# A change to a kernel

A Trainium2 kernel in Tile for eight cores. Each change is traced through the code before it is run; then its result is given, and at the end why.

## The inputs

From the reference program:

~~~python
kernel_name = 'mk_decoder_postln_d1_seqx_r4_3c0ffb'
~~~

The reference program's inputs, by name, type and shape, before any split over the cores:

~~~text
x: bfloat16 [16, 512, 256]
ctx_512: bfloat16 [16, 64, 128]
L0_attn_pre_norm_w: bfloat16 [256]
L0_attn_in_proj_w: bfloat16 [768, 256]
L0_attn_short_w: bfloat16 [768, 1, 3]
L0_attn_short_b: bfloat16 [768]
L0_attn_log_poles: bfloat16 [256, 16, 1]
L0_attn_residues: bfloat16 [256, 16]
L0_attn_D_skip: bfloat16 [256]
L0_attn_out_proj_w: bfloat16 [256, 256]
L0_attn_post_norm_w: bfloat16 [256]
L0_attn_l1_w: bfloat16 [672, 256]
L0_attn_l2_w: bfloat16 [672, 256]
L0_attn_l3_w: bfloat16 [256, 672]
L0_xattn_Wk: bfloat16 [256, 256]
L0_xattn_bk: bfloat16 [256]
L0_xattn_Wq: bfloat16 [256, 256]
L0_xattn_bq: bfloat16 [256]
L0_xattn_Wv: bfloat16 [256, 256]
L0_xattn_bv: bfloat16 [256]
L0_xattn_Wck: bfloat16 [128, 256]
L0_xattn_bck: bfloat16 [256]
L0_xattn_Wcq: bfloat16 [256, 256]
L0_xattn_bcq: bfloat16 [256]
L0_xattn_Wcv: bfloat16 [128, 256]
L0_xattn_bcv: bfloat16 [256]
L0_xattn_Wp: bfloat16 [256, 256]
L0_xattn_bp: bfloat16 [256]
L0_ffn_U1: bfloat16 [256, 64]
L0_ffn_V1: bfloat16 [64, 1024]
L0_ffn_b1: bfloat16 [1024]
L0_ffn_U2: bfloat16 [1024, 64]
L0_ffn_V2: bfloat16 [64, 256]
L0_ffn_b2: bfloat16 [256]
~~~

## The kernel

This version passes the check below.

~~~python
from contextlib import ExitStack
import concourse.bass as bass
import concourse.tile as tile
from concourse import mybir
from concourse.libnrt import (
    PhysicalAddress,
    get_dma_mask_from_physical,
    logical_to_physical_core_id,
)
BF = mybir.dt.bfloat16
F32 = mybir.dt.float32
I32 = mybir.dt.int32
ACTF = mybir.ActivationFunctionType
ALU = mybir.AluOpType
AX = mybir.AxisListType
POOL = mybir.EngineType.Pool
def input_shard_spec():
    ax = ("core_a", "core_b", "hbm")
    return {"x": (ax, None, None), "ctx_512": (ax, None, None)}
class Kern:
    def __init__(self, tc, ins, outs):
        self.tc, self.nc, self.ins, self.outs = tc, tc.nc, ins, outs
        self.ev = 0
    def order(self, cur, prev):
        if prev is not None:
            self.tc.add_manual_dep(
                cur.ins,
                prev.ins.name,
                mybir.DependencyInfo(mybir.DependencyClass.NoSync, mybir.DependencyReason.DATA),
                reason="psum bank group order",
            )
    def mm(self, chain, out, lhsT, rhs, start, stop, **kw):
        i = self.nc.tensor.matmul(out, lhsT=lhsT, rhs=rhs, start=start, stop=stop, **kw)
        self.order(i, chain[0])
        chain[0] = i
        return i
    def tr(self, chain, out, in_, ident):
        i = self.nc.tensor.transpose(out, in_, ident)
        self.order(i, chain[0])
        chain[0] = i
        return i
    def evict(self, out, in_, scale=None):
        nc = self.nc
        self.ev += 1
        if self.ev % 2:
            if scale is None:
                nc.vector.tensor_copy(out, in_)
            else:
                nc.vector.tensor_scalar(out, in_, scale, None, op0=ALU.mult)
        else:
            if scale is None:
                nc.scalar.copy(out, in_)
            else:
                nc.scalar.activation(out, in_, ACTF.Copy, scale=scale)
def kernel(tc, ins, outs):
    nc = tc.nc
    K = Kern(tc, ins, outs)
    order, mm, tr, evict = K.order, K.mm, K.tr, K.evict
    out = outs[0]
    V, A, P = nc.vector, nc.scalar, nc.gpsimd
    L = "L0_attn_"
    X = "L0_xattn_"
    Fp = "L0_ffn_"
    with ExitStack() as es:
        cst = es.enter_context(tc.tile_pool(name="cst", bufs=1))
        wk = es.enter_context(tc.tile_pool(name="wk", bufs=2))
        dram = es.enter_context(tc.tile_pool(name="dram", bufs=1, space=bass.MemoryType.DRAM))
        ps = es.enter_context(tc.tile_pool(name="ps", bufs=4, space=bass.MemoryType.PSUM))
        def C(shape, dt, name):
            return cst.tile(shape, dt, name=name)
        es1 = ExitStack()
        p1 = es1.enter_context(tc.tile_pool(name="p1", bufs=1))
        def C1(shape, dt, name, tag=None):
            return p1.tile(shape, dt, name=name, tag=tag or name)
        ident = C([128, 128], BF, "ident")
        P.memset(ident[:], 1.0)
        P.affine_select(out=ident[:], in_=ident[:], pattern=[[-1, 128]], compare_op=ALU.is_equal,
                        fill=0.0, base=0, channel_multiplier=1)
        pio = C([128, 1], I32, "pio")
        P.iota(pio[:], pattern=[[0, 1]], base=0, channel_multiplier=1)
        taui = C([128, 33], I32, "taui")
        P.iota(taui[:], pattern=[[1, 33]], base=0, channel_multiplier=0)
        nhalf = C([128, 8], F32, "nhalf")
        P.memset(nhalf[:], -0.5)
        zt = C1([32, 256], BF, "zt")
        P.memset(zt[:], 0.0)
        Tm = C1([128, 4, 32, 64], BF, "Tm")
        Bm = C1([128, 2, 32, 128], BF, "Bm")
        Cm = C1([128, 32, 4, 32], BF, "Cm")
        V.memset(Cm[:].rearrange("p b c e -> p (b c e)").bitcast(F32), 0.0)
        P.memset(Bm[:].rearrange("p a b c -> p (a b c)").bitcast(F32), 0.0)
        xs = [C([128, 4, 256], BF, f"x{b}") for b in range(2)]
        def load_x(b):
            nc.sync.dma_start(out=xs[b][:], in_=ins["x"][b].rearrange("(j p) c -> p j c", p=128))
        load_x(0)
        win = C1([128, 6, 256], BF, "win")
        nc.scalar.dma_start(out=win[:], in_=ins[L + "in_proj_w"].rearrange("(m p) c -> p m c", p=128))
        load_x(1)
        swr = C1([6, 384], BF, "swr")
        nc.sync.dma_start(out=swr[:], in_=ins[L + "short_w"].rearrange("(m p) o k -> m (p o k)", p=128))
        vrA = C1([8, 128], BF, "vrA")
        nc.sync.dma_start(out=vrA[0:6, :], in_=ins[L + "short_b"].rearrange("(m p) -> m p", p=128))
        nc.sync.dma_start(out=vrA[6:8, :], in_=ins[L + "pre_norm_w"].rearrange("(m p) -> m p", p=128))
        lp = C([128, 2, 16], BF, "lp")
        nc.sync.dma_start(out=lp[:], in_=ins[L + "log_poles"].rearrange("(h p) s o -> p h (s o)", p=128))
        rs = C([128, 2, 16], BF, "rs")
        nc.sync.dma_start(out=rs[:], in_=ins[L + "residues"].rearrange("(h p) s -> p h s", p=128))
        lpB = C1([128, 2, 512], BF, "lpB")
        lpv = ins[L + "log_poles"].rearrange("(h q d) s o -> q h (d s o)", q=4, d=32)
        rB = C1([128, 2, 512], BF, "rB")
        rv = ins[L + "residues"].rearrange("(h q d) s -> q h (d s)", q=4, d=32)
        for q in range(4):
            nc.sync.dma_start(out=lpB[32 * q : 32 * q + 32], in_=lpv[q].unsqueeze(0).broadcast_to([32, 2, 512]))
        for q in range(4):
            nc.sync.dma_start(out=rB[32 * q : 32 * q + 32], in_=rv[q].unsqueeze(0).broadcast_to([32, 2, 512]))
        vrB = C1([24, 128], BF, "vrB")
        rows = [(0, 2, L + "post_norm_w"), (2, 2, L + "D_skip"), (4, 2, X + "bq"), (6, 2, X + "bk"), (8, 2, X + "bcq"),
                (10, 2, X + "bck"), (12, 8, Fp + "b1"), (20, 2, X + "bv"), (22, 2, X + "bcv")]
        for i, (o, n, name) in enumerate(rows):
            nc.sync.dma_start(out=vrB[o : o + n, :], in_=ins[name].rearrange("(m p) -> m p", p=128))
        wout = C1([128, 2, 256], BF, "wout")
        nc.sync.dma_start(out=wout[:], in_=ins[L + "out_proj_w"].rearrange("(m p) c -> p m c", p=128))
        w12 = []
        for i, n in enumerate(("l1_w", "l2_w")):
            t = C1([112, 6, 256], BF, n)
            nc.sync.dma_start(out=t[:], in_=ins[L + n].rearrange("(m p) c -> p m c", p=112))
            w12.append(t)
        w3 = C1([128, 2, 672], BF, "w3")
        nc.sync.dma_start(out=w3[:], in_=ins[L + "l3_w"].rearrange("(m p) f -> p m f", p=128))
        W = {}
        for n in ("Wq", "Wk", "Wv", "Wcq", "Wp"):
            t = C([128, 2, 256], BF, n)
            nc.sync.dma_start(out=t[:], in_=ins[X + n].rearrange("(k p) c -> p k c", p=128))
            W[n] = t
        for n in ("Wck", "Wcv"):
            t = C([128, 256], BF, n)
            nc.sync.dma_start(out=t[:], in_=ins[X + n][:, :])
            W[n] = t
        ctx = C([128, 128], BF, "ctx")
        nc.sync.dma_start(out=ctx[:], in_=ins["ctx_512"].rearrange("b t c -> (b t) c"))
        U1 = C([128, 2, 64], BF, "U1")
        nc.sync.dma_start(out=U1[:], in_=ins[Fp + "U1"].rearrange("(k p) r -> p k r", p=128))
        V1 = C([64, 1024], BF, "V1")
        nc.sync.dma_start(out=V1[:], in_=ins[Fp + "V1"][:, :])
        U2 = C([128, 8, 64], BF, "U2")
        nc.sync.dma_start(out=U2[:], in_=ins[Fp + "U2"].rearrange("(k p) r -> p k r", p=128))
        V2 = C([64, 256], BF, "V2")
        nc.sync.dma_start(out=V2[:], in_=ins[Fp + "V2"][:, :])
        bpB = C([128, 256], BF, "bpB")
        nc.sync.dma_start(out=bpB[:], in_=ins[X + "bp"].rearrange("(o c) -> o c", o=1).broadcast_to([128, 256]))
        b2B = C([128, 256], BF, "b2B")
        nc.sync.dma_start(out=b2B[:], in_=ins[Fp + "b2"].rearrange("(o c) -> o c", o=1).broadcast_to([128, 256]))
        pti = C([128, 3], I32, "pti")
        V.tensor_scalar(pti[:, 0:1], pio[:], 31, None, op0=ALU.bitwise_and)
        V.tensor_scalar(pti[:, 1:2], pio[:], 4, 1, op0=ALU.logical_shift_right, op1=ALU.bitwise_and)
        V.tensor_scalar(pti[:, 2:3], pio[:], 4, 7, op0=ALU.logical_shift_right, op1=ALU.bitwise_and)
        ptf = C([128, 3], F32, "ptf")
        V.tensor_copy(ptf[:], pti[:])
        t31 = C([128, 1], F32, "t31")
        V.tensor_scalar(t31[:], ptf[:, 0:1], -1.0, 31.0, op0=ALU.mult, op1=ALU.add)
        hm = C([128, 2], F32, "hm")
        V.tensor_scalar(hm[:, 0:1], ptf[:, 1:2], -1.0, 1.0, op0=ALU.mult, op1=ALU.add)
        V.tensor_copy(hm[:, 1:2], ptf[:, 1:2])
        hmask = C([128, 8], F32, "hmask")
        for i in range(8):
            V.tensor_scalar(hmask[:, i : i + 1], ptf[:, 2:3], float(i), None, op0=ALU.is_equal)
        tau = C([128, 33], F32, "tau")
        V.tensor_scalar(tau[:], taui[:], -1.0, 32.0, op0=ALU.mult, op1=ALU.add)
        def rsqrt(dst, src, mul, eps, n):
            t = wk.tile([128, 4], F32, tag="rsq", name="rsq", bufs=4)
            V.tensor_scalar(t[:, :n], src, mul, eps, op0=ALU.mult, op1=ALU.add)
            P.tensor_tensor(dst, t[:, :n], nhalf[:, :n], op=ALU.pow)
        ptv = ps.tile([128, 26], BF, tag="mm", name="ptv")
        ch = [None]
        for k in range(3):
            tr(ch, ptv[:, 6 * k : 6 * k + 6], swr[:].rearrange("m (p k) -> m k p", k=3)[:, k, :], ident[0:6, 0:6])
        tr(ch, ptv[:, 18:26], vrA[:], ident[0:8, 0:8])
        vA = C([128, 26], F32, "vA")
        V.tensor_copy(vA[:], ptv[:])
        prew = vA[:, 24:26]
        def sw(k, m):
            return vA[:, 6 * k + m : 6 * k + m + 1]
        def sb(m):
            return vA[:, 18 + m : 19 + m]
        xnT = C1([128, 2, 2, 514], BF, "xnT")
        V.memset(xnT[:, :, :, 0:2], 0.0)
        for b in range(2):
            rstd = wk.tile([128, 4], F32, tag="rstd", name="rstd")
            ss = wk.tile([128, 4], F32, tag="ss", name="ss")
            junk = wk.tile([128, 256], BF, tag="junk", name="junk")
            for j in range(4):
                if j < 2:
                    A.activation(junk[:], xs[b][:, j, :], ACTF.Square, accum_out=ss[:, j : j + 1])
                else:
                    st = wk.tile([128, 6], F32, tag="st", name="st", bufs=4)
                    mv = wk.tile([128, 2], F32, tag="mv1", name="mv", bufs=4)
                    V.bn_stats(st[:], xs[b][:, j, :])
                    V.bn_aggr(mv[:], st[:])
                    m2 = wk.tile([128, 1], F32, tag="m2", name="m2", bufs=4)
                    V.tensor_tensor(m2[:], mv[:, 0:1], mv[:, 0:1], op=ALU.mult)
                    V.tensor_scalar(ss[:, j : j + 1], m2[:], mv[:, 1:2], 256.0, op0=ALU.add, op1=ALU.mult)
            rsqrt(rstd[:], ss[:], 1.0 / 256, 1e-6, 4)
            xn = wk.tile([128, 4, 256], BF, tag="xn", name="xn")
            for j in range(4):
                xlast = V.tensor_scalar(xn[:, j, :], xs[b][:, j, :], rstd[:, j : j + 1], None, op0=ALU.mult)
            pt = ps.tile([128, 2, 512], BF, tag="mm", name="pt")
            ch = [None]
            for k in range(2):
                for j in range(4):
                    tr(ch, pt[:, k, 128 * j : 128 * j + 128], xn[:, j, 128 * k : 128 * k + 128], ident[:])
            for k in range(2):
                evict(xnT[:, k, b, 2:514], pt[:, k, :])
        diag = C1([128, 2, 3, 128], BF, "diag")
        inT3 = C1([128, 2, 2, 384], BF, "inT3")
        for m in range(2):
            for k in range(3):
                V.tensor_scalar(diag[:, m, k, :], ident[:], sw(k, 4 + m), None, op0=ALU.mult)
            for k in range(2):
                pt = ps.tile([128, 384], F32, tag="mm", name="ptw")
                mm([None], pt[:], win[:, 4 + m, 128 * k : 128 * k + 128], diag[:, m].rearrange("p a b -> p (a b)"), True, True)
                evict(inT3[:, k, m, :], pt[:], scale=prew[:, k : k + 1])
        inT = C1([128, 2, 512], BF, "inT")
        for k in range(2):
            pt = ps.tile([128, 512], BF, tag="mm", name="ptw")
            ch = [None]
            for m in range(4):
                tr(ch, pt[:, 128 * m : 128 * m + 128], win[:, m, 128 * k : 128 * k + 128], ident[:])
            evict(inT[:, k, :], pt[:], scale=prew[:, k : k + 1])
        ptb = ps.tile([128, 24], BF, tag="mm", name="ptb")
        tr([None], ptb[:], vrB[:], ident[0:24, 0:24])
        vB = C([128, 24], F32, "vB")
        V.tensor_copy(vB[:], ptb[:])
        postw = vB[:, 0:2]
        P.memset(Tm[:].rearrange("p a b c -> p (a b c)").bitcast(F32), 0.0)
        lpf = C1([128, 2, 16], F32, "lpf")
        V.tensor_copy(lpf[:], lp[:])
        rsf = C1([128, 2, 16], F32, "rsf")
        V.tensor_copy(rsf[:], rs[:])
        E1 = C1([128, 2, 32, 16], F32, "E1")
        for h in range(2):
            P.tensor_tensor(E1[:, h], lpf[:, h, :].unsqueeze(1).broadcast_to([128, 32, 16]),
                            tau[:, 1:33].unsqueeze(2).broadcast_to([128, 32, 16]), op=ALU.mult)
        A.activation(E1[:], E1[:], ACTF.Exp)
        hh = C1([128, 2, 32], F32, "hh")
        for h in range(2):
            i = V.tensor_tensor(E1[:, h], E1[:, h], rsf[:, h, :].unsqueeze(1).broadcast_to([128, 32, 16]), op=ALU.mult)
            order(i, xlast)
            V.tensor_reduce(hh[:, h, :], E1[:, h], axis=AX.X, op=ALU.add)
        V.tensor_tensor(hh[:, :, 31], hh[:, :, 31], vB[:, 2:4], op=ALU.add)
        hb = C1([128, 64], BF, "hb")
        V.tensor_copy(hb[:], hh[:].rearrange("p a b -> p (a b)"))
        hT = C1([128, 64], BF, "hT")
        V.transpose(hT[:], hb[:])
        HP = dram.tile([4, 64, 64], BF, name="HP")
        nc.scalar.dma_start(out=HP[:, 32:64, :].rearrange("q a b -> a q b"), in_=zt[:].rearrange("a (q b) -> a q b", q=4))
        for q in range(4):
            (nc.sync, nc.scalar)[q % 2].dma_start(out=HP[q, 0:32, :], in_=hT[32 * q : 32 * q + 32, :])
        hp0 = HP[:]
        for q in range(4):
            src = bass.AP(tensor=hp0.tensor, offset=hp0.offset + q * 4096, ap=[[64, 32], [1, 2048]])
            (nc.sync, nc.scalar)[q % 2].dma_start(out=Tm[32 * q : 32 * q + 32, q, :, :].rearrange("p a b -> p (a b)"), in_=src)
        Bd = C1([128, 2, 32, 16], BF, "Bd")
        Bdf = Bd[:].rearrange("p a b c -> p (a b c)")
        A.activation(Bdf, lpB[:].rearrange("p a b -> p (a b)"), ACTF.Exp, scale=t31[:, 0:1])
        V.tensor_tensor(Bdf, Bdf, rB[:].rearrange("p a b -> p (a b)"), op=ALU.mult)
        for q in range(4):
            for h in range(2):
                P.tensor_copy(Bm[32 * q : 32 * q + 32, h, :, 32 * q + 16 * h : 32 * q + 16 * h + 16],
                              Bd[32 * q : 32 * q + 32, h])
        lp2 = C([128, 32], F32, "lp2")
        V.transpose(lp2[:], lpf[:].rearrange("p a b -> p (a b)"))
        EC = C1([128, 32, 32], F32, "EC")
        P.tensor_tensor(EC[:], lp2[:].unsqueeze(2).broadcast_to([128, 32, 32]),
                        tau[:, 0:32].unsqueeze(1).broadcast_to([128, 32, 32]), op=ALU.mult)
        Cd = C1([128, 32, 32], BF, "Cd")
        A.activation(Cd[:], EC[:], ACTF.Exp)
        for q in range(4):
            (V, P)[q % 2].tensor_copy(Cm[32 * q : 32 * q + 32, :, q, :], Cd[32 * q : 32 * q + 32])
        pd = C([128, 32], F32, "pd")
        A.activation(pd[:], lp2[:], ACTF.Exp, scale=32.0)
        dec = C1([128, 32, 2, 16], F32, "dec")
        P.tensor_copy(dec[:].rearrange("p d b c -> p d (b c)"), pd[:].unsqueeze(2).broadcast_to([128, 32, 32]))
        P.memset(dec[:, :, :, 0], 0.0)
        x2s = C1([128, 2, 2, 512], BF, "x2s")
        U = C1([128, 2, 32, 2, 16], BF, "U")
        def proj1(m, b):
            pz = ps.tile([128, 512], F32, tag="mm", name="pz")
            ch = [None]
            for k in range(2):
                mm(ch, pz[:], inT[:, k, 128 * m : 128 * m + 128], xnT[:, k, b, 2:514], k == 0, k == 1)
            return pz
        for b in range(2):
            for h in range(2):
                pz = ps.tile([128, 512], F32, tag="mm", name="pz")
                ch = [None]
                for k in range(2):
                    for t in range(3):
                        mm(ch, pz[:], inT3[:, k, h, 128 * t : 128 * t + 128], xnT[:, k, b, t : t + 512],
                           k == 0 and t == 0, k == 1 and t == 2)
                v = wk.tile([128, 512], BF, tag="v", name="v")
                A.activation(v[:], pz[:], ACTF.Identity, bias=sb(4 + h))
                m = 2 + h
                pz = proj1(m, b)
                a = wk.tile([128, 512], BF, tag="xv", name="a")
                A.activation(a[:], pz[:], ACTF.Identity, scale=sw(2, m), bias=sb(m))
                for k in (1, 0):
                    s = 2 - k
                    V.scalar_tensor_tensor(a[:, s:512], pz[:, 0 : 512 - s], sw(k, m), a[:, s:512], op0=ALU.mult, op1=ALU.add)
                V.tensor_tensor(a[:], a[:], v[:], op=ALU.mult)
                V.transpose(U[:, h, :, b, :].rearrange("p d c -> p c d"), a[:].rearrange("p (c t) -> p c t", t=32))
        for b in range(2):
            for h in range(2):
                pz = proj1(h, b)
                t2 = x2s[:, h, b, :]
                A.activation(t2, pz[:], ACTF.Identity, scale=sw(2, h), bias=sb(h))
                for k in (1, 0):
                    s = 2 - k
                    tk = wk.tile([128, 512], BF, tag="tk", name="tk", bufs=4)
                    A.activation(tk[:], pz[:], ACTF.Copy, scale=sw(k, h))
                    P.tensor_tensor(t2[:, s:512], t2[:, s:512], tk[:, 0 : 512 - s], op=ALU.add)
        SB = C1([128, 32, 2, 16], BF, "SB")
        SBm = [C1([128, 32, 2, 16], BF, f"SBm{h}") for h in range(2)]
        for d0 in range(2):
            pS = ps.tile([128, 16, 32], F32, tag="mm", name="pS")
            ch = [None]
            for d in range(16):
                for h in range(2):
                    mm(ch, pS[:, d, :], Bm[:, h, 16 * d0 + d, :],
                       U[:, h, 16 * d0 + d].rearrange("p b c -> p (b c)"), h == 0, h == 1)
            dsl = slice(16 * d0, 16 * d0 + 16)
            V.tensor_tensor_scan(SB[:, dsl].rearrange("p d b c -> p (d b c)"),
                                 dec[:, dsl].rearrange("p d b c -> p (d b c)"),
                                 pS[:].rearrange("p d n -> p (d n)"), 0.0, op0=ALU.mult, op1=ALU.add)
            for h in range(2):
                V.tensor_scalar(SBm[h][:, dsl], SB[:, dsl], hm[:, h : h + 1], None, op0=ALU.mult)
        yT = C([128, 2, 2, 512], BF, "yT")
        for h in range(2):
            pY = ps.tile([128, 32, 2, 16], F32, tag="big", name="pY", bufs=2)
            ch = [None]
            for d in range(32):
                mm(ch, pY[:, d].rearrange("p b c -> p (b c)"), Tm[:].rearrange("p q t g -> p (q t) g")[:, :, h * 32 + d],
                   U[:, h, d].rearrange("p b c -> p (b c)"), d % 16 == 0, False, skip_group_check=True)
            for d in range(32):
                mm(ch, pY[:, d, :, 1:16], Cm[:, d].rearrange("p q t -> p (q t)"), SBm[h][:, d, :, 0:15],
                   False, True, skip_group_check=True)
            for b in range(2):
                yc = wk.tile([128, 512], F32, tag="yc", name="yc")
                V.transpose(yc[:].rearrange("p (c t) -> p c t", t=32), pY[:, :, b, :].rearrange("p d c -> p c d"))
                (V, P)[b].tensor_tensor(yT[:, h, b, :].rearrange("p (c t) -> p c t", t=32), yc[:].rearrange("p (c t) -> p c t", t=32)[:, :, ::-1],
                                x2s[:, h, b, :].rearrange("p (c t) -> p c t", t=32), op=ALU.mult)
        outT = C([128, 2, 256], BF, "outT")
        pt = ps.tile([128, 2, 256], BF, tag="mm", name="ptw")
        ch = [None]
        for m in range(2):
            for k in range(2):
                tr(ch, pt[:, k, 128 * m : 128 * m + 128], wout[:, m, 128 * k : 128 * k + 128], ident[:])
        evict(outT[:], pt[:])
        lT = []
        for i in range(2):
            t = C([128, 2, 672], BF, f"lT{i}")
            for k in range(2):
                pt = ps.tile([128, 672], BF, tag="mm", name="ptw")
                ch = [None]
                for m in range(6):
                    tr(ch, pt[:, 112 * m : 112 * m + 112], w12[i][:, m, 128 * k : 128 * k + 128], ident[0:112, 0:112])
                evict(t[:, k, :], pt[:], scale=postw[:, k : k + 1])
            lT.append(t)
        l3T = C([112, 6, 256], BF, "l3T")
        for f0 in range(2):
            pt = ps.tile([112, 3, 256], BF, tag="mm", name="ptw")
            ch = [None]
            for f in range(3):
                for m in range(2):
                    tr(ch, pt[:, f, 128 * m : 128 * m + 128],
                       w3[:, m, 112 * (3 * f0 + f) : 112 * (3 * f0 + f) + 112], ident[:])
            evict(l3T[:, 3 * f0 : 3 * f0 + 3, :], pt[:])
        es1.close()
        at = es.enter_context(tc.tile_pool(name="at", bufs=2, reuse_waits="tile"))
        fin = C([128, 2, 4, 256], BF, "fin")
        every = C([128, 8, 2, 4, 256], BF, "every")
        Vaug = C([128, 2, 4, 16, 17], BF, "Vaug")
        P.memset(Vaug[:, :, :, :, 16:17], 1.0)
        ctxT = C([128, 2, 2, 64], BF, "ctxT")
        kcm = C([128, 2, 2, 4, 2, 64], BF, "kcm")
        Vc = C([128, 2, 8, 34], BF, "Vc")
        row0 = C([128, 256], BF, "row0")
        def cross_kv():
            pt = ps.tile([128, 128], BF, tag="mm", name="ptw")
            tr([None], pt[:], ctx[:], ident[:])
            for r in range(2):
                evict(ctxT[:, :, r, :], pt[:].rearrange("p (b t) -> p b t", b=2))
            for g in range(2):
                pk = ps.tile([128, 2, 64], F32, tag="mm", name="pk")
                mm([None], pk[:].rearrange("p b t -> p (b t)"), W["Wck"][:, 128 * g : 128 * g + 128],
                   ctxT[:, :, 0, :], True, True)
                kf = wk.tile([128, 2, 64], BF, tag="kf", name="kf")
                V.tensor_scalar(kf[:], pk[:], vB[:, 10 + g : 11 + g], None, op0=ALU.add)
                for i in range(8):
                    V.tensor_scalar(kcm[:, :, g, i // 2, i % 2, :], kf[:], hmask[:, i : i + 1], None, op0=ALU.mult)
            P.memset(Vc[:], 0.0)
            P.memset(Vc[0:64, :, :, 16:17], 1.0)
            P.memset(Vc[64:128, :, :, 33:34], 1.0)
            for b in range(2):
                pv = ps.tile([128, 8, 2, 16], F32, tag="mm", name="pvc")
                mm([None], pv[:].rearrange("p a e d -> p (a e d)"), ctxT[:, b].rearrange("p r t -> p (r t)"),
                   W["Wcv"][:], True, True)
                V.tensor_copy(Vc[0:64, b, :, 0:16], pv[0:64, :, 0, :])
                A.copy(Vc[64:128, b, :, 17:33], pv[64:128, :, 1, :])
            bvs = C([128, 2], F32, "bvs")
            V.tensor_tensor(bvs[:], vB[:, 20:22], vB[:, 22:24], op=ALU.add)
            bvr = C([128, 2, 128], BF, "bvr")
            V.tensor_copy(bvr[:], bvs[:].unsqueeze(2).broadcast_to([128, 2, 128]))
            pb = ps.tile([128, 256], F32, tag="mm", name="pb")
            ch = [None]
            for k in range(2):
                mm(ch, pb[:], bvr[:, k, :], W["Wp"][:, k, :], k == 0, k == 1)
            V.tensor_tensor(row0[:], pb[:], bpB[:], op=ALU.add)
        def layer_norm(pr, dst):
            mv = wk.tile([128, 2, 2], F32, tag="mv", name="mv", bufs=4)
            for i in range(2):
                st = wk.tile([128, 6], F32, tag="st", name="st", bufs=4)
                V.bn_stats(st[:], pr[:, i, :])
                V.bn_aggr(mv[:, i, :], st[:])
            rstd = wk.tile([128, 2], F32, tag="lrstd", name="lrstd", bufs=4)
            rsqrt(rstd[:], mv[:, :, 1], 1.0, 1e-5, 2)
            for i in range(2):
                V.tensor_scalar(dst[:, i, :], pr[:, i, :], mv[:, i, 0:1], rstd[:, i : i + 1],
                                op0=ALU.subtract, op1=ALU.mult)
        def transposed(src, name):
            t = at.tile([128, 2, 512], BF, tag="aT", name=name, bufs=2)
            pt = ps.tile([128, 2, 512], BF, tag="mm", name="pt")
            ch = [None]
            for k in range(2):
                for j in range(4):
                    tr(ch, pt[:, k, 128 * j : 128 * j + 128], src[:, j, 128 * k : 128 * k + 128], ident[:])
            evict(t[:, 0, :], pt[:, 0, :])
            evict(t[:, 1, :], pt[:, 1, :])
            return t
        x1s = []
        achain = [None]
        def actf(*args, **kw):
            i = A.activation(*args, **kw)
            order(i, achain[0])
            achain[0] = i
        def mlp_stage(b):
            y = at.tile([128, 4, 256], BF, tag="y", name="y")
            sxy = at.tile([128, 4, 256], BF, tag="sxy", name="sxy")
            ss = wk.tile([128, 4], F32, tag="ss", name="ss")
            for jp in range(2):
                po = ps.tile([128, 2, 256], F32, tag="mm", name="po")
                ch = [None]
                for i in range(2):
                    j = 2 * jp + i
                    for k in range(2):
                        mm(ch, po[:, i, :], yT[:, k, b, 128 * j : 128 * j + 128], outT[:, k, :], k == 0, False)
                    mm(ch, po[:, i, :], ident[:], xs[b][:, j, :], False, True)
                junk = wk.tile([128, 256], BF, tag="junk", name="junk")
                for i in range(2):
                    A.activation(junk[:], po[:, i, :], ACTF.Square, accum_out=ss[:, 2 * jp + i : 2 * jp + i + 1])
                V.tensor_copy(y[:, 2 * jp : 2 * jp + 2, :], po[:])
                P.tensor_tensor(sxy[:, 2 * jp : 2 * jp + 2, :], y[:, 2 * jp : 2 * jp + 2, :], xs[b][:, 2 * jp : 2 * jp + 2, :], op=ALU.add)
            rstd = wk.tile([128, 4], F32, tag="rstd", name="rstd")
            rsqrt(rstd[:], ss[:], 1.0 / 256, 1e-6, 4)
            zm = wk.tile([128, 4, 256], BF, tag="xn", name="zm")
            for j in range(4):
                V.tensor_scalar(zm[:, j, :], y[:, j, :], rstd[:, j : j + 1], None, op0=ALU.mult)
            zT = transposed(zm, "zT")
            yield
            gm = at.tile([112, 6, 512], BF, tag="gm", name="gm", bufs=1)
            for f in range(6):
                p12 = []
                for i in range(2):
                    pl = ps.tile([112, 512], F32, tag="mm", name="pl")
                    ch = [None]
                    for k in range(2):
                        mm(ch, pl[:], lT[i][:, k, 112 * f : 112 * f + 112], zT[:, k, :], k == 0, k == 1)
                    p12.append(pl)
                ge = at.tile([112, 512], BF, tag="ge", name="ge")
                actf(ge[:], p12[0][:], ACTF.Gelu_apprx_tanh)
                V.tensor_tensor(gm[:, f, :], p12[1][:], ge[:], op=ALU.mult)
            yield
            x1 = C([128, 4, 256], BF, f"x1_{b}")
            x1r = C([128, 4, 256], BF, f"x1r_{b}")
            for jp in range(2):
                pr = ps.tile([128, 2, 256], F32, tag="mm", name="pr")
                ch = [None]
                for i in range(2):
                    j = 2 * jp + i
                    for f in range(6):
                        mm(ch, pr[:, i, :], gm[:, f, 128 * j : 128 * j + 128], l3T[:, f, :], f == 0, False)
                    mm(ch, pr[:, i, :], ident[:], sxy[:, j, :], False, True)
                layer_norm(pr, x1[:, 2 * jp : 2 * jp + 2, :])
                P.tensor_tensor(x1r[:, 2 * jp : 2 * jp + 2, :], x1[:, 2 * jp : 2 * jp + 2, :],
                                row0[:].unsqueeze(1).broadcast_to([128, 2, 256]), op=ALU.add)
            x1s.append((x1, x1r))
            yield
        def attn_stage(b):
            x1 = x1s[b][0]
            xT = transposed(x1, "x1T")
            qT = at.tile([128, 2, 512], BF, tag="qT", name="qT")
            cqT = at.tile([128, 2, 512], BF, tag="cqT", name="cqT")
            km = [at.tile([128, 8, 512], BF, tag="km", name="km", bufs=3) for _ in range(2)]
            for g in range(2):
                for nm, dst, bo in (("Wq", qT, 4), ("Wcq", cqT, 8)):
                    pq = ps.tile([128, 512], F32, tag="mm", name="pq")
                    ch = [None]
                    for k in range(2):
                        mm(ch, pq[:], W[nm][:, k, 128 * g : 128 * g + 128], xT[:, k, :], k == 0, k == 1)
                    V.tensor_scalar(dst[:, g, :], pq[:], vB[:, bo + g : bo + g + 1], None, op0=ALU.add)
                pq = ps.tile([128, 512], F32, tag="mm", name="pq")
                ch = [None]
                for k in range(2):
                    mm(ch, pq[:], W["Wk"][:, k, 128 * g : 128 * g + 128], xT[:, k, :], k == 0, k == 1)
                kk = at.tile([128, 512], BF, tag="kk", name="kk")
                V.tensor_scalar(kk[:], pq[:], vB[:, 6 + g : 7 + g], None, op0=ALU.add)
                for i in range(8):
                    V.tensor_scalar(km[g][:, i, :], kk[:], hmask[:, i : i + 1], None, op0=ALU.mult)
            for jp in range(2):
                pv = ps.tile([128, 2, 256], F32, tag="mm", name="pvv")
                ch = [None]
                for i in range(2):
                    j = 2 * jp + i
                    for k in range(2):
                        mm(ch, pv[:, i, :], xT[:, k, 128 * j : 128 * j + 128], W["Wv"][:, k, :], k == 0, k == 1)
                V.tensor_copy(Vaug[:, b, 2 * jp : 2 * jp + 2, :, 0:16],
                              pv[:].rearrange("p i (h d) -> p i h d", d=16))
            ys = at.tile([128, 4, 16, 16], BF, tag="ys", name="ys")
            yc = at.tile([128, 4, 16, 16], BF, tag="ycr", name="ycr")
            yield
            def normalise(po, dst, hq):
                R = wk.tile([128, 4, 4], F32, tag="R", name="R", bufs=4)
                V.reciprocal(R[:], po[:, :, :, 16])
                V.tensor_tensor(dst[:, :, 4 * hq : 4 * hq + 4, :], po[:, :, :, 0:16],
                                R[:].unsqueeze(3).broadcast_to([128, 4, 4, 16]), op=ALU.mult)
            pts = {}
            pos = {}
            def exp_unit(hq, pieces, key):
                S = ps.tile([128, 1024], F32, tag="big", name="S", bufs=2)
                ch = [None]
                for (h, kt, off, n) in pieces:
                    mm(ch, S[:, off : off + n], km[hq // 2][:, h % 8, 128 * kt : 128 * kt + 128],
                       qT[:, hq // 2, 128 * kt : 512], True, True)
                PT = at.tile([128, 1024], BF, tag="PT", name="PT", bufs=8)
                actf(PT[:], S[:], ACTF.Exp, scale=0.25)
                for (h, kt, off, n) in pieces:
                    pts[h, kt] = (PT, off)
                if key == "B":
                    for o in (0, 512):
                        v = PT[:, o : o + 512].rearrange("p (a t) -> p a t", t=128)[:, 0:4:3, :]
                        P.affine_select(out=v, in_=v, pattern=[[0, 2], [1, 128]],
                                        compare_op=ALU.is_ge, fill=0.0, base=0, channel_multiplier=-1)
                else:
                    n = 2 if key == "A" else 4
                    v = PT[:].rearrange("p (a t) -> p a t", a=n)[:, :, 0:128]
                    P.affine_select(out=v, in_=v, pattern=[[0, n], [1, 128]],
                                    compare_op=ALU.is_ge, fill=0.0, base=0, channel_multiplier=-1)
            def unit_a(hq, p):
                h0, h1 = 4 * hq + 2 * p, 4 * hq + 2 * p + 1
                exp_unit(hq, [(h0, 0, 0, 512), (h1, 0, 512, 512)], "A")
            def unit_b(hq, p):
                h0, h1 = 4 * hq + 2 * p, 4 * hq + 2 * p + 1
                exp_unit(hq, [(h0, 1, 0, 384), (h0, 3, 384, 128), (h1, 1, 512, 384), (h1, 3, 896, 128)], "B")
            def unit_c(hq):
                exp_unit(hq, [(4 * hq + i, 2, 256 * i, 256) for i in range(4)], "C")
            def unit_x(hq):
                S = ps.tile([128, 1024], F32, tag="big", name="S", bufs=2)
                ch = [None]
                for p in range(2):
                    j = (2 * hq + p) % 4
                    mm(ch, S[:, 512 * p : 512 * p + 512], kcm[:, b, hq // 2, j].rearrange("p e t -> p (e t)"),
                       cqT[:, hq // 2, :], True, True)
                PT = at.tile([128, 1024], BF, tag="PT", name="PT", bufs=8)
                actf(PT[:], S[:], ACTF.Exp, scale=0.25)
                pts["x", hq] = PT
            def pv_pair(hq, p):
                if p == 0:
                    pos[hq] = (ps.tile([128, 4, 4, 17], F32, tag="mm", name="po"), [None])
                po, ch = pos[hq]
                for i in (2 * p, 2 * p + 1):
                    h = 4 * hq + i
                    for qt in range(4):
                        for kt in range(qt + 1):
                            PT, off = pts[h, kt]
                            o = off + 128 * (qt - kt)
                            mm(ch, po[:, qt, i, :], PT[:, o : o + 128], Vaug[:, b, kt, h, :], kt == 0, kt == qt)
                if p == 1:
                    normalise(po, ys, hq)
            def pv_x(hq):
                PT = pts["x", hq]
                po = ps.tile([128, 4, 4, 17], F32, tag="mm", name="po")
                ch = [None]
                for p in range(2):
                    for qt in range(4):
                        mm(ch, po[:, qt, 2 * p : 2 * p + 2, :], PT[:, 512 * p + 128 * qt : 512 * p + 128 * qt + 128],
                           Vc[:, b, 2 * hq + p, :], True, True)
                normalise(po, yc, hq)
            for hq in range(4):
                unit_c(hq)
                if hq:
                    pv_pair(hq - 1, 1)
                unit_a(hq, 0)
                if hq:
                    pv_x(hq - 1)
                unit_b(hq, 0)
                yield
                unit_a(hq, 1)
                pv_pair(hq, 0)
                unit_b(hq, 1)
                unit_x(hq)
                yield
            pv_pair(3, 1)
            pv_x(3)
            yield
            yaT = at.tile([128, 2, 512], BF, tag="aT", name="yaT", bufs=2)
            for g in range(2):
                pt = ps.tile([128, 512], F32, tag="mm", name="pya")
                ch = [None]
                for qt in range(4):
                    for i, s in enumerate((ys, yc)):
                        mm(ch, pt[:, 128 * qt : 128 * qt + 128],
                           s[:, qt, 8 * g : 8 * g + 8, :].rearrange("p h d -> p (h d)"), ident[:], i == 0, i == 1)
                evict(yaT[:, g, :], pt[:])
            yield yaT
        def tail_stage(b, yaT):
            x1r = x1s[b][1]
            x2r = at.tile([128, 4, 256], BF, tag="x2r", name="x2r")
            x2 = at.tile([128, 4, 256], BF, tag="x2", name="x2")
            for jp in range(2):
                pr = ps.tile([128, 2, 256], F32, tag="mm", name="pr")
                ch = [None]
                for i in range(2):
                    j = 2 * jp + i
                    for k in range(2):
                        mm(ch, pr[:, i, :], yaT[:, k, 128 * j : 128 * j + 128], W["Wp"][:, k, :], k == 0, False)
                    mm(ch, pr[:, i, :], ident[:], x1r[:, j, :], False, True)
                layer_norm(pr, x2[:, 2 * jp : 2 * jp + 2, :])
                P.tensor_tensor(x2r[:, 2 * jp : 2 * jp + 2, :], x2[:, 2 * jp : 2 * jp + 2, :],
                                b2B[:].unsqueeze(1).broadcast_to([128, 2, 256]), op=ALU.add)
            xT = transposed(x2, "x2T")
            pp = ps.tile([64, 512], F32, tag="mm", name="pp")
            ch = [None]
            for k in range(2):
                mm(ch, pp[:], U1[:, k, :], xT[:, k, :], k == 0, k == 1)
            pT = wk.tile([64, 512], BF, tag="pT", name="pT")
            evict(pT[:], pp[:])
            ht = at.tile([128, 8, 512], BF, tag="ht", name="ht", bufs=1)
            for f in range(8):
                ph = ps.tile([128, 512], F32, tag="mm", name="ph")
                mm([None], ph[:], V1[:, 128 * f : 128 * f + 128], pT[:], True, True)
                actf(ht[:, f, :], ph[:], ACTF.Gelu_apprx_tanh, bias=vB[:, 12 + f : 13 + f])
            pq = ps.tile([64, 512], F32, tag="mm", name="pqq")
            ch = [None]
            for f in range(8):
                mm(ch, pq[:], U2[:, f, :], ht[:, f, :], f == 0, f == 7)
            qT = wk.tile([64, 512], BF, tag="qq", name="qq")
            evict(qT[:], pq[:])
            for jp in range(2):
                pr = ps.tile([128, 2, 256], F32, tag="mm", name="pr")
                ch = [None]
                for i in range(2):
                    j = 2 * jp + i
                    mm(ch, pr[:, i, :], qT[:, 128 * j : 128 * j + 128], V2[:], True, False)
                    mm(ch, pr[:, i, :], ident[:], x2r[:, j, :], False, True)
                layer_norm(pr, fin[:, b, 2 * jp : 2 * jp + 2, :])
        def exchange(b, cc):
            recv = cc.sems[b]
            for arm in tc.SwitchCoreId([POOL], n=128):
                rank = arm.logical % 8
                dst = logical_to_physical_core_id(arm.logical - rank, arm.node_id_4, trn_type="TRN2")
                pa = PhysicalAddress.from_phys(dst)
                mask = get_dma_mask_from_physical(int(arm) % 128, dst)
                cc.remote_dma(every[:, rank, b].rearrange("p j c -> p (j c)"),
                              fin[:, b].rearrange("p j c -> p (j c)"),
                              remote_sem=recv, pid=pa.pnc, routing_id=pa.rid, dma_engine_mask=mask)
                if rank == 0:
                    cc.wait_inc(recv, 4 * 16 + 4 * 8, acquire=[every[:, :, b]])
            ov = out.rearrange("(r b) (j p) c -> b r p j c", r=8, b=2, p=128)
            for r in range(8):
                nc.sync.dma_start(out=ov[b, r], in_=every[:, r, b])
        def run(g, n):
            r = None
            for _ in range(n):
                r = next(g)
            return r
        m0, m1 = mlp_stage(0), mlp_stage(1)
        run(m0, 1)
        run(m1, 1)
        cross_kv()
        run(m0, 2)
        run(m1, 1)
        a0, a1 = attn_stage(0), attn_stage(1)
        run(a0, 1)
        run(m1, 1)
        run(a0, 2)
        for r in range(8):
            P.memset(every[:, r].rearrange("p b j c -> p (b j c)").bitcast(F32), 0.0)
        run(a0, 4)
        run(a1, 1)
        run(a0, 3)
        run(a1, 3)
        ya0 = run(a0, 1)
        tail_stage(0, ya0)
        run(a1, 6)
        ya1 = run(a1, 1)
        with tc.collective(replica_groups=[list(range(8))], shared_outs=[every[:]], sems=2) as cc:
            exchange(0, cc)
            tail_stage(1, ya1)
            exchange(1, cc)
~~~

## The check

Each version is built for the chip and then run in the instruction-level simulator with its race detector on. The run must end, and the outputs must be finite and agree with the reference within bounds. A version can fail by a data race, a semaphore race, a deadlock, NaN or inf, wrong values, a read of memory that it has not written, or a refusal by the build. The simulator fills memory that was never written with NaN and refuses most reads of bytes that still belong to an earlier tile. Tile gives a tile its slot at its first write; tiles of one tag take their slots in the order in which the code first writes them, while other ready work may be reordered; a deadlock over slots is found when the kernel is built.

## Change 1, to the kernel above

~~~diff
--- before.py
+++ after.py
@@ -169,7 +169,7 @@
         def rsqrt(dst, src, mul, eps, n):
             t = wk.tile([128, 4], F32, tag="rsq", name="rsq", bufs=4)
             V.tensor_scalar(t[:, :n], src, mul, eps, op0=ALU.mult, op1=ALU.add)
-            P.tensor_tensor(dst, t[:, :n], nhalf[:, :n], op=ALU.pow)
+            return P.tensor_tensor(dst, t[:, :n], nhalf[:, :n], op=ALU.pow)
         ptv = ps.tile([128, 26], BF, tag="mm", name="ptv")
         ch = [None]
         for k in range(3):
@@ -231,15 +231,15 @@
         vB = C([128, 24], F32, "vB")
         V.tensor_copy(vB[:], ptb[:])
         postw = vB[:, 0:2]
-        P.memset(Tm[:].rearrange("p a b c -> p (a b c)").bitcast(F32), 0.0)
         lpf = C1([128, 2, 16], F32, "lpf")
         V.tensor_copy(lpf[:], lp[:])
         rsf = C1([128, 2, 16], F32, "rsf")
         V.tensor_copy(rsf[:], rs[:])
         E1 = C1([128, 2, 32, 16], F32, "E1")
         for h in range(2):
-            P.tensor_tensor(E1[:, h], lpf[:, h, :].unsqueeze(1).broadcast_to([128, 32, 16]),
-                            tau[:, 1:33].unsqueeze(2).broadcast_to([128, 32, 16]), op=ALU.mult)
+            plast = P.tensor_tensor(E1[:, h], lpf[:, h, :].unsqueeze(1).broadcast_to([128, 32, 16]),
+                                    tau[:, 1:33].unsqueeze(2).broadcast_to([128, 32, 16]), op=ALU.mult)
+        order(P.memset(Tm[:].rearrange("p a b c -> p (a b c)").bitcast(F32), 0.0), plast)
         A.activation(E1[:], E1[:], ACTF.Exp)
         hh = C1([128, 2, 32], F32, "hh")
         for h in range(2):
@@ -346,7 +346,7 @@
             for b in range(2):
                 yc = wk.tile([128, 512], F32, tag="yc", name="yc")
                 V.transpose(yc[:].rearrange("p (c t) -> p c t", t=32), pY[:, :, b, :].rearrange("p d c -> p c d"))
-                (V, P)[b].tensor_tensor(yT[:, h, b, :].rearrange("p (c t) -> p c t", t=32), yc[:].rearrange("p (c t) -> p c t", t=32)[:, :, ::-1],
+                ylast = (V, P)[b].tensor_tensor(yT[:, h, b, :].rearrange("p (c t) -> p c t", t=32), yc[:].rearrange("p (c t) -> p c t", t=32)[:, :, ::-1],
                                 x2s[:, h, b, :].rearrange("p (c t) -> p c t", t=32), op=ALU.mult)
         outT = C([128, 2, 256], BF, "outT")
         pt = ps.tile([128, 2, 256], BF, tag="mm", name="ptw")
@@ -396,7 +396,7 @@
                 kf = wk.tile([128, 2, 64], BF, tag="kf", name="kf")
                 V.tensor_scalar(kf[:], pk[:], vB[:, 10 + g : 11 + g], None, op0=ALU.add)
                 for i in range(8):
-                    V.tensor_scalar(kcm[:, :, g, i // 2, i % 2, :], kf[:], hmask[:, i : i + 1], None, op0=ALU.mult)
+                    P.tensor_scalar(kcm[:, :, g, i // 2, i % 2, :], kf[:], hmask[:, i : i + 1], None, op0=ALU.mult)
             P.memset(Vc[:], 0.0)
             P.memset(Vc[0:64, :, :, 16:17], 1.0)
             P.memset(Vc[64:128, :, :, 33:34], 1.0)
@@ -415,7 +415,7 @@
             for k in range(2):
                 mm(ch, pb[:], bvr[:, k, :], W["Wp"][:, k, :], k == 0, k == 1)
             V.tensor_tensor(row0[:], pb[:], bpB[:], op=ALU.add)
-        def layer_norm(pr, dst):
+        def layer_norm(pr, dst, act=False):
             mv = wk.tile([128, 2, 2], F32, tag="mv", name="mv", bufs=4)
             for i in range(2):
                 st = wk.tile([128, 6], F32, tag="st", name="st", bufs=4)
@@ -423,7 +423,11 @@
                 V.bn_aggr(mv[:, i, :], st[:])
             rstd = wk.tile([128, 2], F32, tag="lrstd", name="lrstd", bufs=4)
             rsqrt(rstd[:], mv[:, :, 1], 1.0, 1e-5, 2)
-            for i in range(2):
+            if act:
+                nm = wk.tile([128, 1], F32, tag="nm", name="nm", bufs=4)
+                V.tensor_scalar(nm[:], mv[:, 1, 0:1], rstd[:, 1:2], -1.0, op0=ALU.mult, op1=ALU.mult)
+                A.activation(dst[:, 1, :], pr[:, 1, :], ACTF.Identity, scale=rstd[:, 1:2], bias=nm[:])
+            for i in range(1 if act else 2):
                 V.tensor_scalar(dst[:, i, :], pr[:, i, :], mv[:, i, 0:1], rstd[:, i : i + 1],
                                 op0=ALU.subtract, op1=ALU.mult)
         def transposed(src, name):
@@ -458,9 +462,11 @@
                 for i in range(2):
                     A.activation(junk[:], po[:, i, :], ACTF.Square, accum_out=ss[:, 2 * jp + i : 2 * jp + i + 1])
                 V.tensor_copy(y[:, 2 * jp : 2 * jp + 2, :], po[:])
-                P.tensor_tensor(sxy[:, 2 * jp : 2 * jp + 2, :], y[:, 2 * jp : 2 * jp + 2, :], xs[b][:, 2 * jp : 2 * jp + 2, :], op=ALU.add)
             rstd = wk.tile([128, 4], F32, tag="rstd", name="rstd")
-            rsqrt(rstd[:], ss[:], 1.0 / 256, 1e-6, 4)
+            rlast = rsqrt(rstd[:], ss[:], 1.0 / 256, 1e-6, 4)
+            for jp in range(2):
+                sl = slice(2 * jp, 2 * jp + 2)
+                order(P.tensor_tensor(sxy[:, sl, :], y[:, sl, :], xs[b][:, sl, :], op=ALU.add), rlast)
             zm = wk.tile([128, 4, 256], BF, tag="xn", name="zm")
             for j in range(4):
                 V.tensor_scalar(zm[:, j, :], y[:, j, :], rstd[:, j : j + 1], None, op0=ALU.mult)
@@ -489,7 +495,7 @@
                     for f in range(6):
                         mm(ch, pr[:, i, :], gm[:, f, 128 * j : 128 * j + 128], l3T[:, f, :], f == 0, False)
                     mm(ch, pr[:, i, :], ident[:], sxy[:, j, :], False, True)
-                layer_norm(pr, x1[:, 2 * jp : 2 * jp + 2, :])
+                layer_norm(pr, x1[:, 2 * jp : 2 * jp + 2, :], act=True)
                 P.tensor_tensor(x1r[:, 2 * jp : 2 * jp + 2, :], x1[:, 2 * jp : 2 * jp + 2, :],
                                 row0[:].unsqueeze(1).broadcast_to([128, 2, 256]), op=ALU.add)
             x1s.append((x1, x1r))
@@ -636,6 +642,7 @@
                 layer_norm(pr, x2[:, 2 * jp : 2 * jp + 2, :])
                 P.tensor_tensor(x2r[:, 2 * jp : 2 * jp + 2, :], x2[:, 2 * jp : 2 * jp + 2, :],
                                 b2B[:].unsqueeze(1).broadcast_to([128, 2, 256]), op=ALU.add)
+            yield
             xT = transposed(x2, "x2T")
             pp = ps.tile([64, 512], F32, tag="mm", name="pp")
             ch = [None]
@@ -643,11 +650,13 @@
                 mm(ch, pp[:], U1[:, k, :], xT[:, k, :], k == 0, k == 1)
             pT = wk.tile([64, 512], BF, tag="pT", name="pT")
             evict(pT[:], pp[:])
+            yield
             ht = at.tile([128, 8, 512], BF, tag="ht", name="ht", bufs=1)
             for f in range(8):
                 ph = ps.tile([128, 512], F32, tag="mm", name="ph")
                 mm([None], ph[:], V1[:, 128 * f : 128 * f + 128], pT[:], True, True)
                 actf(ht[:, f, :], ph[:], ACTF.Gelu_apprx_tanh, bias=vB[:, 12 + f : 13 + f])
+            yield
             pq = ps.tile([64, 512], F32, tag="mm", name="pqq")
             ch = [None]
             for f in range(8):
@@ -662,6 +671,7 @@
                     mm(ch, pr[:, i, :], qT[:, 128 * j : 128 * j + 128], V2[:], True, False)
                     mm(ch, pr[:, i, :], ident[:], x2r[:, j, :], False, True)
                 layer_norm(pr, fin[:, b, 2 * jp : 2 * jp + 2, :])
+            yield
         def exchange(b, cc):
             recv = cc.sems[b]
             for arm in tc.SwitchCoreId([POOL], n=128):
@@ -685,24 +695,34 @@
         m0, m1 = mlp_stage(0), mlp_stage(1)
         run(m0, 1)
         run(m1, 1)
+        run(m0, 1)
         cross_kv()
-        run(m0, 2)
+        run(m0, 1)
         run(m1, 1)
         a0, a1 = attn_stage(0), attn_stage(1)
         run(a0, 1)
         run(m1, 1)
         run(a0, 2)
         for r in range(8):
-            P.memset(every[:, r].rearrange("p b j c -> p (b j c)").bitcast(F32), 0.0)
+            order(P.memset(every[:, r].rearrange("p b j c -> p (b j c)").bitcast(F32), 0.0), ylast)
         run(a0, 4)
         run(a1, 1)
-        run(a0, 3)
+        run(a0, 2)
+        run(a1, 1)
+        run(a0, 1)
+        ya0 = run(a0, 1)
+        run(a1, 1)
+        t0, t1 = tail_stage(0, ya0), None
+        run(t0, 1)
+        run(a1, 2)
+        run(t0, 1)
+        run(a1, 1)
+        run(t0, 1)
+        run(a1, 1)
+        run(t0, 1)
         run(a1, 3)
-        ya0 = run(a0, 1)
-        tail_stage(0, ya0)
-        run(a1, 6)
         ya1 = run(a1, 1)
         with tc.collective(replica_groups=[list(range(8))], shared_outs=[every[:]], sems=2) as cc:
             exchange(0, cc)
-            tail_stage(1, ya1)
+            run(tail_stage(1, ya1), 4)
             exchange(1, cc)
~~~

### Trace

1. Hunks in order.
 - `rsqrt` returns its P `pow` instruction.
 - The `Tm` memset moves below the two `E1` products and is ordered after `plast`.
 - `ylast` names the `yT` product.
 - The `kcm` masking moves from V to P.
 - `layer_norm` gains `act`, with a tag `nm` (4 slots) and an A write of half 1.
 - The `sxy` adds move after the `rsqrt`, ordered after `rlast`.
 - mlp stage 3 uses `act=True`.
 - `tail_stage` becomes a generator with four yields.
 - The driver interleaves m0/cross_kv, a0/a1 and t0/a1, and orders the `every` memsets after `ylast`.

2. `Tm`: could a DMA write land before the zeroing? The memset still stands in the code before `HP` and before the DMAs `out=Tm[32 * q : ...]`, so Tile sees memset then DMA as write after write and keeps a wait. `plast` needs `lpf` and `tau`, and neither needs `Tm`. Both ends of the added edge are on P, and GpSimd takes its instructions in order. No cycle arises.

3. `ylast`: after the loops h=0,1 and b=0,1 it holds `(V, P)[1]`, the P product for h=1, b=1. The eight memsets of `every` are P instructions too, so the NoSync edge is a queue order on one engine. `ylast` depends on `pY`, `x2s` and `yc`, none of which comes from `every`. The memsets still precede the collective in the code, and `shared_outs=[every[:]]` is unchanged.

4. `kcm` on P: `kf` is SBUF bf16, `hmask` is SBUF fp32 `[128,1]`, and `kcm` is SBUF bf16. The Trainium skill's ban on PSUM for GpSimd does not bite, because `pk` is still read by V in `V.tensor_scalar(kf[:], pk[:], ...)`. The slice `kcm[:, :, g, i // 2, i % 2, :]` is `[128,2,64]`, as is `kf`. V to P is a tracked dependency. `kf` has 2 slots for g=0,1.

5. `layer_norm(act=True)`: `nm = mean * rstd * -1`, then A computes `rstd*x + nm`, which equals `(x-mean)*rstd`. Shapes: `mv[:, 1, 0:1]` and `rstd[:, 1:2]` are `[128,1]` fp32; `pr[:, 1, :]` and `dst[:, 1, :]` are `[128,256]`. The V loop then runs only i=0, so both halves of `dst` are written before `x1r` reads them.
 Could V on half 0 collide with A on half 1? `pr` is 2×256×4 = 2048 bytes, one bank, and the skill does count reads against reads as a collision. Tile serializes same-bank accesses of two engines within a tensor, so these two reads are ordered. `Identity` with pointer scale and bias is also the form used with `sw(2, m)` and `sb(m)`.

6. `sxy`: the adds read `y` and `xs[b]`, both in SBUF and both written before. `rlast` needs `ss` and `nhalf`, and neither needs `sxy`. For jp=0,1 `sl` covers j 0..1 and 2..3, the full tile. Stage 3 reads it two runs later. The edges go P to P.

7. m0/m1/cross_kv: m0 is run 1, 1, 1 and m1 is run 1, 1, 1. `row0` is written in `cross_kv`, which still precedes m0's third part with its read `row0[:]`. `gm` has one slot: m0 part 2 writes it, m0 part 3 reads it, and only then does m1 part 2 write. Appends to `x1s` are m0 then m1, and `a0` first runs after m0's.

8. Yield counts. An attention generator has 1 (projections) + 8 + 1 + 1 = 11 yields.
 - a0: 1+2+4+2+1 = 10, then `ya0` is the 11th.
 - a1: 1+1+1+2+1+1+3 = 10, then `ya1` is the 11th.
 - t0: four runs for four yields, and tail 1 uses `run(..., 4)`.
 No `StopIteration`, and both `fin` halves are complete before their exchanges.

9. `PT`, 8 slots: can the interleave need a ninth? After a0's 9th yield (hq=3 done, `pv_pair(3,0)` has freed A0 and B0) the live tiles are C, A1, B1 and X: 4. a1's next part writes C, A0 and B0, so 7 are live. a0's next part runs `pv_pair(3, 1)` and `pv_x(3)` and frees its four. a1's second part then goes from 3 to 4, frees 2 at `pv_pair(0,0)`, and reaches 4 with B1 and X. A middle hq peaks at 5 when `unit_c` precedes `pv_pair(hq-1,1)`. Seven is the peak.
 If slots were instead taken strictly in rotation, a1's B0 (26) would take the slot of a0's C3 (18), freed by `pv_pair(3,1)`. Those matmuls use already written PTs and the already open `pos[3]`, so they depend on nothing of a1 and can go first.

10. PSUM `mm`, 4 slots, with an open `pos` held across tails.
 - After a1 yield 3, `pos[0]` is open; t0 part 1 takes two `pr` tiles in turn.
 - a1 yields 4–5 close `pos[0]` and open `pos[1]`; t0 part 2 takes `pt` and `pp`.
 - a1 yield 6 closes `pos[1]` and does not open `pos[2]`; t0 part 3 runs eight short `ph` tiles with nothing held.
 - a1 yield 7 opens `pos[2]`; t0 part 4 takes `pqq`, `pr`, `pr`.
 At most one slot is held and the others drain within each part. The `S` tiles of tag `big` are consumed by their own `actf`.

11. Other tags.
 - `aT` (2): zT0, zT1, x1T0, x1T1, yaT0, x2T0, yaT1, x2T1. Each reuses the tile two earlier, whose readers stand before it: yaT0 is read in t0 part 1, before yaT1 is written.
 - `km` (3): a1's second tile needs a0's g=0 tile, read in hq 0 and 1; a0 has passed yield 7 (hq=2).
 - `ht` (1): t0 part 4 reads it before tail 1 writes.
 - `pT`, `qq`, `x2` and `x2r` have two slots for two tails.

12. `achain` with interleaved Gelu and Exp follows code order, and by steps 9–11 every slot needed is freed by earlier code or by independent matmuls. Does the parity of `evict` move? m0 part 2 has none, and none lies between t0's two single evictions, so each keeps its engine. The growth in SBUF is one small tag.

13. Weighing: no count overruns, every moved read has its writer earlier, and each new edge joins same-engine instructions without a cycle. The riskiest new access is a1's first three `PT` writes while a0's last four live; `bufs=8` and the following `pv_pair(3, 1)` close it. The forecast is a pass.

Verdict before the run: it passes the check (chance of passing: 89 in 100).

### Result

The version passed the check.

## Why change 1 passed

A near version read memory that it had not written, or went out of bounds:

~~~text
concourse.bass_interp.WorkerFailure: Worker process crashed during simulation: 1 (exit code 1), 2 (exit code 1), 3 (exit code 1), 4 (exit code 1), 5 (exit code 1), 6 (exit code 1), 7 (exit code 1), 8 (exit code 1)
Worker 1 raised RuntimeError: Attempt to read data for sbuf tensor row0_795 (id: 124) accessed memory that's uninitialized
(The other workers' errors are in this exception's `raised`, and on stderr.)
~~~

From that version to this one:

~~~diff
--- before.py
+++ after.py
@@ -696,6 +696,7 @@
         run(m0, 1)
         run(m1, 1)
-        run(m0, 2)
+        run(m0, 1)
         cross_kv()
+        run(m0, 1)
         run(m1, 1)
         a0, a1 = attn_stage(0), attn_stage(1)
~~~

It holds. The place where it could most easily break is the driver's reordering of `m0` against `cross_kv()`. `mlp_stage` yields three times, and only its third part reads `row0[:]`, in the `P.tensor_tensor(x1r[...]...)` add. The only write of `row0` is `V.tensor_tensor(row0[:], pb[:], bpB[:], op=ALU.add)`, inside `cross_kv`.

The driver runs `m0` once, then once more, which stops at the yield after `gm`. Then it calls `cross_kv()`, and `run(m0, 1)` after that runs the third part, so the write stands before the read in program order and Tile adds the wait.

The near version had `run(m0, 2)` ahead of `cross_kv()`, which traced the read of `row0` before any write. Its message names that tile: `sbuf tensor row0_795 ... uninitialized`. The printed difference is that one call split around `cross_kv()`.

The rule comes from the code and the check: Tile derives dependencies in the order the code issues accesses, so a later write cannot feed an earlier read, and the simulator refuses most reads of unwritten bytes, this read of `row0` among them.

The kernel before the change was safe because `cross_kv()` preceded `run(m0, 2)`.

On a chip. No chip run of this version is shown, and a pass in the simulator leaves that open.

The trace in hindsight. Step 7 decided it: it found `row0` written in `cross_kv` ahead of "m0's third part with its read `row0[:]`", which is what the near version broke. Recounted: 11 yields for each attention stage, four for the tail, seven live `PT` tiles of eight slots, and rotation numbers 18 and 26 sharing a slot. Step 13 names the `PT` overlap as riskiest; the near run instead shows `row0` as the fragile spot, though step 7 had closed it. The pass settles, for the simulator, the doubts over `mm`, `PT` and `km` slots and the `act` path of `layer_norm`. The fewer-slot cases are not run.

To carry over. When calls to generator stages are split or moved past a function that fills a tile, count the yields and check that the part reading that tile is issued after the call that first writes it.
